# A change to a kernel

A Trainium2 kernel in raw Bass. Each change is traced through the code before it is run; then its result is given, and at the end why.

## The inputs

From the reference program:

~~~python
kernel_name = 'mk_cond_seq_d1_seqx_r4_0da689'
~~~

The reference program's inputs, by name, type and shape:

~~~text
x: float32 [16, 256, 256]
condB_t: float32 [16]
L0_cond_W1: float32 [128, 512]
L0_cond_b1: float32 [512]
L0_cond_W2: float32 [512, 512]
L0_cond_b2: float32 [512]
L0_cond_Wsc: float32 [512, 256]
L0_cond_bsc: float32 [256]
L0_cond_Wsh: float32 [512, 256]
L0_cond_bsh: float32 [256]
L0_cond_gamma: float32 [256, 256]
L0_cond_beta: float32 [256, 256]
L0_cond_W_in: float32 [256, 256]
L0_cond_b_in: float32 [256]
L0_cond_W_out: float32 [256, 256]
L0_cond_b_out: float32 [256]
~~~

## The kernel

This version passes the check below.

~~~python
from contextlib import ExitStack
import math
import numpy as np
import concourse.bass as bass
from concourse import mybir
F32 = mybir.dt.float32
BF16 = mybir.dt.bfloat16
ALU = mybir.AluOpType
ACT = mybir.ActivationFunctionType
AX = mybir.AxisListType
P = 128
B, S, D = 16, 256, 256
E = 128
H = 4 * E
C = D // P
KH = H // P
BP = 2
NP = B // BP
EPS = 1e-5
assert C == 2
GROUPS = ((0, 1), (1, 2), (2, 3), (3, 5), (5, 7), (7, NP))
CHAIN_OF_STEP = {0: 2, 1: 3, 3: 4, 5: 5}
N_WARM = 12
POOL_ONLY = (4, 6)
PRODUCTS = ["Y0", "Y1"] + [f"{layer}{p + 2 if layer == 'Y' else p}" for p in range(NP - 2) for layer in "YO"] + [f"O{NP - 2}", f"O{NP - 1}"]
ACCUMULATORS = 3
WARM_AFTER = 4
WARM_BETWEEN = 2
TURN_1 = 6.25
TURN_2 = 17.0 / 512.0
TURN_3 = 2.0 * math.pi - TURN_1 - TURN_2
ROUND = 1.5 * 2.0 ** 23
PI_BELOW = 3.1415925
COL_B1, COL_B2, COL_BSC, COL_BSH, COL_BIN, COL_BOUT = 0, KH, 2 * KH, 2 * KH + C, 2 * KH + 2 * C, 2 * KH + 3 * C
N_BIAS = 2 * KH + 4 * C
COL_FREQ, COL_TURNS, COL_PHASE = 0, 1, 2
def build(nc, x, t, w1, w2, wsc, wsh, biases, gamma, beta, w_in, w_out, enc, out):
    with ExitStack() as ctx:
        def sb(name, shape, dt=F32):
            return ctx.enter_context(nc.sbuf_tensor(name, shape, dt))
        def sem(name):
            return ctx.enter_context(nc.semaphore(name))
        x_sb = sb("x_sb", [P, NP, C, BP, S])
        act1 = sb("act1", [P, NP, C, BP, S])
        act2 = sb("act2", [P, NP, C, BP, S])
        o_sb = sb("o_sb", [P, NP, C, BP, S])
        squares = sb("squares", [P, S], BF16)
        w1_sb = sb("w1_sb", [P, H])
        w2_sb = sb("w2_sb", [P, KH, H])
        wss_sb = sb("wss_sb", [P, KH, 2, D])
        win_sb = sb("win_sb", [P, C, D])
        wout_sb = sb("wout_sb", [P, C, D])
        gamma_sb = sb("gamma_sb", [P, C, S])
        beta_sb = sb("beta_sb", [P, C, S])
        bias_sb = sb("bias_sb", [P, N_BIAS])
        enc_sb = sb("enc_sb", [P, 3])
        t_sb = sb("t_sb", [P, B])
        mean_w = sb("mean_w", [P, P])
        wsum = sb("wsum", [P, C])
        wmean = sb("wmean", [P, C])
        minus_half = sb("minus_half", [P, B])
        zeros = sb("zeros", [P, 512], BF16)
        angle = sb("angle", [P, B])
        turns = sb("turns", [P, B])
        h0 = sb("h0", [P, B])
        h1 = sb("h1", [P, KH, B])
        h2 = sb("h2", [P, KH, B])
        cond = sb("cond", [P, 2, C, B])
        mean_b = sb("mean_b", [P, 1])
        b_in_c = sb("b_in_c", [P, C])
        bn = sb("bn", [P, B, 6])
        part = sb("part", [P, B, 2])
        dev = sb("dev", [P, B])
        dev2 = sb("dev2", [P, B])
        neg_m1 = sb("neg_m1", [P, B])
        var1 = sb("var1", [P, B])
        rstd1 = sb("rstd1", [P, B])
        rowsum = sb("rowsum", [P, NP, C, BP])
        shift2 = sb("shift2", [P, NP, C, BP])
        wrow = sb("wrow", [P, NP, C, BP])
        wrow_sum = sb("wrow_sum", [P, NP, BP])
        sumsq = sb("sumsq", [P, NP, C, BP])
        sumsq_sum = sb("sumsq_sum", [P, NP, BP])
        var2 = sb("var2", [P, NP, BP])
        rstd2 = sb("rstd2", [P, NP, BP])
        big = [ctx.enter_context(nc.psum_tensor(f"big{i}", [P, C, BP * S], F32)) for i in range(ACCUMULATORS)]
        stat1 = ctx.enter_context(nc.psum_tensor("stat1", [P, 512], F32))
        stat2 = ctx.enter_context(nc.psum_tensor("stat2", [P, 512], F32))
        t_in, enc_in, w1_in, bias_in, w2_in = sem("t_in"), sem("enc_in"), sem("w1_in"), sem("bias_in"), sem("w2_in")
        wsc_in, wsh_in, win_in, wout_in = sem("wsc_in"), sem("wsh_in"), sem("win_in"), sem("wout_in")
        gamma_in, beta_in = sem("gamma_in"), sem("beta_in")
        x_in = [sem(f"x_in{p}") for p in range(NP)]
        out_done = sem("out_done")
        enc_step = sem("enc_step")
        zeros_set, consts_set = sem("zeros_set"), sem("consts_set")
        h0_ready, h1_mm, h1_ready = sem("h0_ready"), sem("h1_mm"), sem("h1_ready")
        h2_mm, h2_ready, cond_mm, cond_ready = sem("h2_mm"), sem("h2_ready"), sem("cond_mm"), sem("cond_ready")
        wsum_ready, wmean_ready = sem("wsum_ready"), sem("wmean_ready")
        mean_b_mm, mean_b_ready, b_in_c_ready = sem("mean_b_mm"), sem("mean_b_ready"), sem("b_in_c_ready")
        bn_done, part_ready = sem("bn_done"), sem("part_ready")
        mean1_mm, dev_ready, dev2_ready = sem("mean1_mm"), sem("dev_ready"), sem("dev2_ready")
        negm1_ready, var1_mm, var1_ready = sem("negm1_ready"), sem("var1_mm"), sem("var1_ready")
        rstd1_ready, centred, scaled, z1_ready = sem("rstd1_ready"), sem("centred"), sem("scaled"), sem("z1_ready")
        scaled_first, z1_first_ready = sem("scaled_first"), sem("z1_first_ready")
        act1_ready, mean2_mm, y_mm = sem("act1_ready"), sem("mean2_mm"), sem("y_mm")
        wrow_ready, wrow_sum_ready, sumsq_sum_ready = sem("wrow_ready"), sem("wrow_sum_ready"), sem("sumsq_sum_ready")
        shift2_ready, squared, var2_mm, var2_ready = sem("shift2_ready"), sem("squared"), sem("var2_mm"), sem("var2_ready")
        rstd2_ready, weighted, z2_ready, act2_ready = sem("rstd2_ready"), sem("weighted"), sem("z2_ready"), sem("act2_ready")
        o_mm, o_ready = sem("o_mm"), sem("o_ready")
        def bias_col(col, k=0):
            return bias_sb[:, col + k:col + k + 1]
        def pool_batches(p):
            return range(BP) if p in POOL_ONLY else range(1, BP)
        def pool_count(p):
            return sum(len(pool_batches(q)) for q in range(p))
        def dve_count(p):
            return BP * p - pool_count(p)
        def y_slot(p):
            return big[PRODUCTS.index(f"Y{p}") % ACCUMULATORS]
        def o_slot(p):
            return big[PRODUCTS.index(f"O{p}") % ACCUMULATORS]
        def wait_accumulator(pe, name):
            n = PRODUCTS.index(name)
            if n >= ACCUMULATORS:
                last = PRODUCTS[n - ACCUMULATORS]
                q = int(last[1:])
                if last[0] == "Y":
                    pe.wait_ge(weighted, C * BP * (q + 1))
                else:
                    pe.wait_ge(o_ready, C * (q + 1))
        block = ctx.enter_context(nc.Block())
        @block.sync
        def _(sp):
            def load_x(p):
                sp.dma_start(x_sb[:, p], x[p]).then_inc(x_in[p], 16)
            sp.dma_start(t_sb[:], t.rearrange("(a b) -> a b", a=1).to_broadcast([P, B])).then_inc(t_in, 16)
            sp.dma_start(enc_sb[:], enc).then_inc(enc_in, 16)
            sp.dma_start(bias_sb[:], biases).then_inc(bias_in, 16)
            sp.dma_start(w1_sb[:], w1).then_inc(w1_in, 16)
            sp.dma_start(w2_sb[:], w2.rearrange("(k p) n -> p k n", p=P)).then_inc(w2_in, 16)
            load_x(0)
            sp.dma_start(wss_sb[:, :, 0, :], wsc.rearrange("(k p) n -> p k n", p=P)).then_inc(wsc_in, 16)
            sp.dma_start(wss_sb[:, :, 1, :], wsh.rearrange("(k p) n -> p k n", p=P)).then_inc(wsh_in, 16)
            load_x(1)
            sp.dma_start(gamma_sb[:], gamma).then_inc(gamma_in, 16)
            sp.dma_start(beta_sb[:], beta).then_inc(beta_in, 16)
            sp.dma_start(win_sb[:], w_in.rearrange("(k p) n -> p k n", p=P)).then_inc(win_in, 16)
            load_x(2)
            load_x(3)
            sp.dma_start(wout_sb[:], w_out.rearrange("(k p) n -> p k n", p=P)).then_inc(wout_in, 16)
            for p in range(4, NP):
                load_x(p)
            for p in range(NP):
                for c in range(C):
                    sp.wait_ge(o_ready, C * p + c + 1)
                    sp.dma_start(out[p, :, c], o_sb[:, p, c]).then_inc(out_done, 16)
            sp.wait_ge(out_done, 16 * C * NP)
        @block.gpsimd
        def _(pool):
            nc.gpsimd.memset(minus_half[:], -0.5)
            nc.gpsimd.memset(mean_w[:], 1.0 / P).then_inc(consts_set, 1)
            pool.wait_ge(consts_set, 1)
            def layer1_rstd(g):
                lo, hi = BP * GROUPS[g][0], BP * GROUPS[g][1]
                pool.wait_ge(var1_ready, g + 1)
                nc.gpsimd.tensor_tensor(rstd1[:, lo:hi], var1[:, lo:hi], minus_half[:, lo:hi], ALU.pow).then_inc(rstd1_ready, 1)
            def layer1_input(p):
                if p == 0:
                    pool.wait_ge(gamma_in, 16)
                    pool.wait_ge(beta_in, 16)
                for n, b in enumerate(pool_batches(p)):
                    pool.wait_ge(centred, pool_count(p) + n + 1)
                    nc.gpsimd.tensor_tensor(act1[:, p, :, b], act1[:, p, :, b], gamma_sb[:], ALU.mult).then_inc(scaled, 1)
                for n, b in enumerate(pool_batches(p)):
                    pool.wait_ge(scaled, pool_count(p) + n + 1)
                    nc.gpsimd.tensor_tensor(act1[:, p, :, b], act1[:, p, :, b], beta_sb[:], ALU.add).then_inc(z1_ready, 1)
            def layer2_rstd(p):
                pool.wait_ge(var2_ready, p + 1)
                nc.gpsimd.tensor_tensor(rstd2[:, p], var2[:, p], minus_half[:, 0:BP], ALU.pow).then_inc(rstd2_ready, 1)
            for p in range(3):
                layer1_rstd(p)
                layer1_input(p)
            layer1_rstd(3)
            for p in range(NP):
                if CHAIN_OF_STEP.get(p + 1, 0) > 3:
                    layer1_rstd(CHAIN_OF_STEP[p + 1])
                layer2_rstd(p)
                if p + 3 < NP:
                    layer1_input(p + 3)
        @block.scalar
        def _(act):
            nc.scalar.preload_act_table_set("silu_and_others")
            act.wait_ge(enc_step, 8)
            nc.scalar.activation(h0[:], angle[:], ACT.Sin).then_inc(h0_ready, 1)
            act.wait_ge(h1_mm, 1)
            act.wait_ge(bias_in, 16)
            for k in range(KH):
                nc.scalar.activation(h1[:, k], big[0][:, 0, k * B:(k + 1) * B], ACT.Silu,
                                     bias=bias_col(COL_B1, k)).then_inc(h1_ready, 1)
            def modulated_silu(buf, p, b, c, **kw):
                i = BP * p + b
                return nc.scalar.activation(buf[:, c, b], buf[:, c, b], ACT.Silu, bias=cond[:, 1, c, i:i + 1],
                                            scale=cond[:, 0, c, i:i + 1], **kw)
            def activate1(p):
                act.wait_ge(z1_ready, pool_count(p + 1))
                act.wait_ge(z1_first_ready, dve_count(p + 1))
                for c in range(C):
                    for b in range(BP):
                        modulated_silu(act1[:, p], p, b, c,
                                       accum_out=rowsum[:, p, c, b:b + 1]).then_inc(act1_ready, 1)
            def square2(p):
                act.wait_ge(shift2_ready, p + 1)
                for c in range(C):
                    act.wait_ge(y_mm, C * p + c + 1)
                    for b in range(BP):
                        if C * BP * p + BP * c + b:
                            act.wait_ge(squared, C * BP * p + BP * c + b)
                        nc.scalar.activation(squares[:], y_slot(p)[:, c, b * S:(b + 1) * S], ACT.Square,
                                             bias=shift2[:, p, c, b:b + 1],
                                             accum_out=sumsq[:, p, c, b:b + 1]).then_inc(squared, 1)
            def activate2(p):
                for b in range(BP):
                    act.wait_ge(z2_ready, BP * p + b + 1)
                    for c in range(C):
                        modulated_silu(act2[:, p], p, b, c).then_inc(act2_ready, 1)
            act.wait_ge(cond_ready, 1)
            activate1(0)
            activate1(1)
            for p in range(NP):
                square2(p)
                if p > 0:
                    activate2(p - 1)
                if p + 2 < NP:
                    activate1(p + 2)
            activate2(NP - 1)
        @block.vector
        def _(dve):
            nc.vector.memset(zeros[:], 0.0).then_inc(zeros_set, 1)
            dve.wait_ge(t_in, 16)
            dve.wait_ge(enc_in, 16)
            nc.vector.tensor_scalar(angle[:], t_sb[:], 5000.0, enc_sb[:, COL_FREQ:COL_FREQ + 1],
                                    ALU.mult, ALU.mult).then_inc(enc_step, 1)
            dve.wait_ge(enc_step, 1)
            nc.vector.tensor_scalar(turns[:], angle[:], 1.0 / (2.0 * math.pi), enc_sb[:, COL_TURNS:COL_TURNS + 1],
                                    ALU.mult, ALU.add).then_inc(enc_step, 1)
            dve.wait_ge(enc_step, 2)
            nc.vector.tensor_scalar(turns[:], turns[:], ROUND, -ROUND, ALU.add, ALU.add).then_inc(enc_step, 1)
            for n, part_of_turn in enumerate((TURN_1, TURN_2, TURN_3)):
                dve.wait_ge(enc_step, 3 + n)
                nc.vector.scalar_tensor_tensor(angle[:], turns[:], -part_of_turn, angle[:],
                                               ALU.mult, ALU.add).then_inc(enc_step, 1)
            dve.wait_ge(enc_step, 6)
            nc.vector.tensor_scalar(angle[:], angle[:], enc_sb[:, COL_PHASE:COL_PHASE + 1], PI_BELOW,
                                    ALU.add, ALU.min).then_inc(enc_step, 1)
            dve.wait_ge(enc_step, 7)
            nc.vector.tensor_scalar(angle[:], angle[:], -PI_BELOW, None, ALU.max).then_inc(enc_step, 1)
            def stats1(p):
                dve.wait_ge(x_in[p], 16)
                for b in range(BP * p, BP * (p + 1)):
                    nc.vector.bn_stats(bn[:, b], x_sb[:, p, :, b % BP]).then_inc(bn_done, 1)
                for b in range(BP * p, BP * (p + 1)):
                    dve.wait_ge(bn_done, b + 1)
                    nc.vector.bn_aggr(part[:, b], bn[:, b]).then_inc(part_ready, 1)
            def stats1_deviation(g):
                lo, hi = BP * GROUPS[g][0], BP * GROUPS[g][1]
                dve.wait_ge(mean1_mm, g + 1)
                nc.vector.tensor_tensor(dev[:, lo:hi], part[:, lo:hi, 0], stat1[:, lo:hi], ALU.subtract).then_inc(dev_ready, 1)
                nc.vector.tensor_scalar(neg_m1[:, lo:hi], stat1[:, lo:hi], -1.0, None, ALU.mult).then_inc(negm1_ready, 1)
                dve.wait_ge(dev_ready, g + 1)
                nc.vector.tensor_tensor(dev2[:, lo:hi], dev[:, lo:hi], dev[:, lo:hi], ALU.mult).then_inc(dev2_ready, 1)
            def stats1_variance(g):
                lo, hi = BP * GROUPS[g][0], BP * GROUPS[g][1]
                dve.wait_ge(var1_mm, g + 1)
                nc.vector.tensor_scalar(var1[:, lo:hi], stat1[:, lo:hi], EPS, None, ALU.add).then_inc(var1_ready, 1)
            def group_of(p):
                return next(n for n, (lo, hi) in enumerate(GROUPS) if lo <= p < hi)
            def centre1(p):
                dve.wait_ge(rstd1_ready, group_of(p) + 1)
                dve.wait_ge(negm1_ready, group_of(p) + 1)
                for b in pool_batches(p):
                    i = BP * p + b
                    nc.vector.tensor_scalar(act1[:, p, :, b], x_sb[:, p, :, b], neg_m1[:, i:i + 1], rstd1[:, i:i + 1],
                                            ALU.add, ALU.mult).then_inc(centred, 1)
            def weigh_first(p):
                if p == 0:
                    dve.wait_ge(gamma_in, 16)
                    dve.wait_ge(beta_in, 16)
                dve.wait_ge(negm1_ready, group_of(p) + 1)
                nc.vector.scalar_tensor_tensor(act1[:, p, :, 0], x_sb[:, p, :, 0], neg_m1[:, BP * p:BP * p + 1], gamma_sb[:],
                                               ALU.add, ALU.mult).then_inc(scaled_first, 1)
                dve.wait_ge(rstd1_ready, group_of(p) + 1)
                dve.wait_ge(scaled_first, dve_count(p + 1))
                nc.vector.scalar_tensor_tensor(act1[:, p, :, 0], act1[:, p, :, 0], rstd1[:, BP * p:BP * p + 1], beta_sb[:],
                                               ALU.mult, ALU.add).then_inc(z1_first_ready, 1)
            def mean2_partial(p):
                dve.wait_ge(act1_ready, C * BP * (p + 1))
                nc.vector.tensor_tensor(wrow[:, p], rowsum[:, p], wmean[:].unsqueeze(2).to_broadcast([P, C, BP]),
                                        ALU.mult).then_inc(wrow_ready, 1)
                dve.wait_ge(wrow_ready, p + 1)
                nc.vector.tensor_tensor(wrow_sum[:, p], wrow[:, p, 0], wrow[:, p, 1], ALU.add).then_inc(wrow_sum_ready, 1)
            def mean_shift2(p):
                dve.wait_ge(mean2_mm, p + 1)
                nc.vector.tensor_tensor(shift2[:, p], b_in_c[:].unsqueeze(2).to_broadcast([P, C, BP]),
                                        stat2[:, 0:BP].unsqueeze(1).to_broadcast([P, C, BP]),
                                        ALU.subtract).then_inc(shift2_ready, 1)
            def variance2(p):
                dve.wait_ge(var2_mm, p + 1)
                nc.vector.tensor_scalar(var2[:, p], stat2[:, 0:BP], float(P) / (S * D), EPS,
                                        ALU.mult, ALU.add).then_inc(var2_ready, 1)
            def sum_squares2(p):
                dve.wait_ge(squared, C * BP * (p + 1))
                nc.vector.tensor_tensor(sumsq_sum[:, p], sumsq[:, p, 0], sumsq[:, p, 1], ALU.add).then_inc(sumsq_sum_ready, 1)
            def weight2(p):
                for c in range(C):
                    for b in range(BP):
                        nc.vector.scalar_tensor_tensor(act2[:, p, c, b], y_slot(p)[:, c, b * S:(b + 1) * S],
                                                       shift2[:, p, c, b:b + 1], gamma_sb[:, c],
                                                       ALU.add, ALU.mult).then_inc(weighted, 1)
            def normalise2(p):
                dve.wait_ge(rstd2_ready, p + 1)
                dve.wait_ge(weighted, C * BP * (p + 1))
                for b in range(BP):
                    nc.vector.scalar_tensor_tensor(act2[:, p, :, b], act2[:, p, :, b], rstd2[:, p, b:b + 1],
                                                   beta_sb[:], ALU.mult, ALU.add).then_inc(z2_ready, 1)
            def finish(p):
                for c in range(C):
                    dve.wait_ge(o_mm, C * p + c + 1)
                    nc.vector.scalar_tensor_tensor(o_sb[:, p, c].rearrange("q b s -> q (b s)"), o_slot(p)[:, c],
                                                   bias_col(COL_BOUT, c),
                                                   x_sb[:, p, c].rearrange("q b s -> q (b s)"),
                                                   ALU.add, ALU.add).then_inc(o_ready, 1)
            stats1(0)
            stats1_deviation(0)
            stats1_variance(0)
            dve.wait_ge(bias_in, 16)
            dve.wait_ge(h2_mm, 1)
            nc.vector.tensor_tensor(h2[:], big[1][:, 0, 0:KH * B].rearrange("p (k b) -> p k b", k=KH),
                                    bias_sb[:, COL_B2:COL_B2 + KH].unsqueeze(2).to_broadcast([P, KH, B]),
                                    ALU.add).then_inc(h2_ready, 1)
            centre1(0)
            stats1(1)
            weigh_first(0)
            stats1_deviation(1)
            dve.wait_ge(mean_b_mm, 1)
            nc.vector.tensor_scalar(mean_b[:], stat2[:, 0:1], 1.0 / C, None, ALU.mult).then_inc(mean_b_ready, 1)
            dve.wait_ge(win_in, 16)
            nc.vector.tensor_reduce(wsum[:], win_sb[:], AX.X, ALU.add).then_inc(wsum_ready, 1)
            dve.wait_ge(mean_b_ready, 1)
            nc.vector.tensor_scalar(b_in_c[:], bias_sb[:, COL_BIN:COL_BIN + C], mean_b[:, 0:1], None,
                                    ALU.subtract).then_inc(b_in_c_ready, 1)
            dve.wait_ge(wsum_ready, 1)
            nc.vector.tensor_scalar(wmean[:], wsum[:], float(P) / (S * D), None, ALU.mult).then_inc(wmean_ready, 1)
            stats1(2)
            stats1_variance(1)
            dve.wait_ge(cond_mm, 1)
            nc.vector.tensor_tensor(cond[:].rearrange("p a c b -> p (a c) b"),
                                    big[2][:, 0, 0:2 * C * B].rearrange("p (k b) -> p k b", k=2 * C),
                                    bias_sb[:, COL_BSC:COL_BSC + 2 * C].unsqueeze(2).to_broadcast([P, 2 * C, B]),
                                    ALU.add).then_inc(cond_ready, 1)
            stats1_deviation(2)
            centre1(1)
            weigh_first(1)
            dve.wait_ge(wmean_ready, 1)
            dve.wait_ge(b_in_c_ready, 1)
            mean2_partial(0)
            stats1(3)
            stats1_variance(2)
            mean_shift2(0)
            stats1(4)
            centre1(2)
            mean2_partial(1)
            weigh_first(2)
            mean_shift2(1)
            stats1_deviation(3)
            sum_squares2(0)
            stats1(5)
            weight2(0)
            stats1_variance(3)
            variance2(0)
            mean2_partial(2)
            centre1(3)
            normalise2(0)
            mean_shift2(2)
            sum_squares2(1)
            weigh_first(3)
            weight2(1)
            centre1(4)
            variance2(1)
            mean2_partial(3)
            stats1(6)
            normalise2(1)
            mean_shift2(3)
            stats1_deviation(4)
            sum_squares2(2)
            weight2(2)
            stats1_variance(4)
            variance2(2)
            finish(0)
            stats1(7)
            mean2_partial(4)
            centre1(5)
            weigh_first(5)
            normalise2(2)
            sum_squares2(3)
            weight2(3)
            for p in range(4, NP):
                mean_shift2(p)
                if CHAIN_OF_STEP.get(p):
                    stats1_deviation(CHAIN_OF_STEP[p])
                finish(p - 3)
                if CHAIN_OF_STEP.get(p):
                    stats1_variance(CHAIN_OF_STEP[p])
                variance2(p - 1)
                if p + 2 < NP:
                    centre1(p + 2)
                    if p + 2 not in POOL_ONLY:
                        weigh_first(p + 2)
                if p + 1 < NP:
                    mean2_partial(p + 1)
                normalise2(p - 1)
                sum_squares2(p)
                weight2(p)
            variance2(NP - 1)
            finish(NP - 3)
            normalise2(NP - 1)
            finish(NP - 2)
            finish(NP - 1)
        @block.tensor
        def _(pe):
            def warm(n):
                for _ in range(n):
                    nc.tensor.matmul(big[2][:, 1], zeros[:, 0:P], zeros[:], start=True, stop=True)
            def mean1(g):
                lo, hi = BP * GROUPS[g][0], BP * GROUPS[g][1]
                if g > 0:
                    pe.wait_ge(var1_ready, g)
                pe.wait_ge(part_ready, hi)
                nc.tensor.matmul(stat1[:, lo:hi], mean_w[:], part[:, lo:hi, 0], start=True, stop=True).then_inc(mean1_mm, 1)
            def variance1(g):
                lo, hi = BP * GROUPS[g][0], BP * GROUPS[g][1]
                pe.wait_ge(negm1_ready, g + 1)
                pe.wait_ge(dev2_ready, g + 1)
                nc.tensor.matmul(stat1[:, lo:hi], mean_w[:], part[:, lo:hi, 1], start=True, stop=False)
                nc.tensor.matmul(stat1[:, lo:hi], mean_w[:], dev2[:, lo:hi], start=False, stop=True).then_inc(var1_mm, 1)
            def product(acc, w, act_in, c, chunk_wait=None):
                for k in range(C):
                    if chunk_wait is not None:
                        chunk_wait(k)
                    mm = nc.tensor.matmul(acc[:, c], w[:, k, c * P:(c + 1) * P],
                                          act_in[:, k].rearrange("p b s -> p (b s)"),
                                          start=(k == 0), stop=(k == C - 1))
                return mm
            def mean2(p):
                pe.wait_ge(wrow_sum_ready, p + 1)
                if p == 0:
                    pe.wait_ge(mean_b_ready, 1)
                elif p == 1:
                    pe.wait_ge(shift2_ready, 1)
                else:
                    pe.wait_ge(var2_ready, p - 1)
                nc.tensor.matmul(stat2[:, 0:BP], mean_w[:], wrow_sum[:, p], start=True, stop=True).then_inc(mean2_mm, 1)
            def variance2(p):
                if p < NP - 1:
                    pe.wait_ge(shift2_ready, p + 2)
                else:
                    pe.wait_ge(var2_ready, p)
                pe.wait_ge(sumsq_sum_ready, p + 1)
                nc.tensor.matmul(stat2[:, 0:BP], mean_w[:], sumsq_sum[:, p], start=True, stop=True).then_inc(var2_mm, 1)
            def layer2(p, c):
                if c == 0:
                    wait_accumulator(pe, f"O{p}")
                    pe.wait_ge(act2_ready, C * BP * (p + 1))
                    if p == 0:
                        pe.wait_ge(wout_in, 16)
                product(o_slot(p), wout_sb, act2[:, p], c).then_inc(o_mm, 1)
            pe.wait_ge(zeros_set, 1)
            warm(N_WARM)
            pe.wait_ge(h0_ready, 1)
            pe.wait_ge(w1_in, 16)
            for n in range(KH):
                mm = nc.tensor.matmul(big[0][:, 0, n * B:(n + 1) * B], w1_sb[:, n * P:(n + 1) * P], h0[:], start=True, stop=True)
            mm.then_inc(h1_mm, 1)
            warm(4)
            pe.wait_ge(h1_ready, KH)
            pe.wait_ge(w2_in, 16)
            pe.wait_ge(consts_set, 1)
            for n in range(KH):
                for k in range(KH):
                    mm = nc.tensor.matmul(big[1][:, 0, n * B:(n + 1) * B], w2_sb[:, k, n * P:(n + 1) * P], h1[:, k],
                                          start=(k == 0), stop=(k == KH - 1))
                warm(WARM_BETWEEN)
                if n == 1:
                    mean1(0)
                if n == 2:
                    variance1(0)
            mm.then_inc(h2_mm, 1)
            pe.wait_ge(bias_in, 16)
            for c in range(C):
                mm = nc.tensor.matmul(stat2[:, 0:1], mean_w[:], bias_col(COL_BIN, c), start=(c == 0), stop=(c == C - 1))
            mm.then_inc(mean_b_mm, 1)
            warm(2)
            pe.wait_ge(h2_ready, 1)
            pe.wait_ge(wsc_in, 16)
            pe.wait_ge(wsh_in, 16)
            for n in range(2 * C):
                for k in range(KH):
                    mm = nc.tensor.matmul(big[2][:, 0, n * B:(n + 1) * B], wss_sb[:, k, n // C, (n % C) * P:(n % C + 1) * P],
                                          h2[:, k], start=(k == 0), stop=(k == KH - 1))
                if n < 2 * C - 1:
                    warm(WARM_BETWEEN)
                if n == 1:
                    mean1(1)
                if n == 2:
                    variance1(1)
            mm.then_inc(cond_mm, 1)
            warm(WARM_AFTER)
            pe.wait_ge(win_in, 16)
            mean1(2)
            pe.wait_ge(cond_ready, 1)
            for p in range(NP):
                wait_accumulator(pe, f"Y{p}")
                product(y_slot(p), win_sb, act1[:, p], 0,
                        lambda k: pe.wait_ge(act1_ready, C * BP * p + BP * (k + 1))).then_inc(y_mm, 1)
                if p == 0:
                    variance1(2)
                elif CHAIN_OF_STEP.get(p):
                    mean1(CHAIN_OF_STEP[p])
                mean2(p)
                product(y_slot(p), win_sb, act1[:, p], 1).then_inc(y_mm, 1)
                if p > 0 and CHAIN_OF_STEP.get(p):
                    variance1(CHAIN_OF_STEP[p])
                if p > 0:
                    variance2(p - 1)
                if p >= 2:
                    layer2(p - 2, 0)
                    if p == NP - 1:
                        variance2(p)
                    layer2(p - 2, 1)
            for p in range(NP - 2, NP):
                layer2(p, 0)
                layer2(p, 1)
def kernel(x, condB_t, L0_cond_W1, L0_cond_b1, L0_cond_W2, L0_cond_b2, L0_cond_Wsc, L0_cond_bsc, L0_cond_Wsh,
           L0_cond_bsh, L0_cond_gamma, L0_cond_beta, L0_cond_W_in, L0_cond_b_in, L0_cond_W_out, L0_cond_b_out):
    import concourse.bacc as bacc
    from concourse.bass_utils import run_bass_kernel_spmd
    def cols(a):
        return np.asarray(a).reshape(-1, P).T
    def features_first(a):
        return np.ascontiguousarray(np.asarray(a).T.reshape(C, P, S).transpose(1, 0, 2))
    half = E // 2
    freqs = np.exp(np.arange(half, dtype=np.float32) * np.float32(-math.log(10000.0) / (half - 1)))
    enc = np.zeros((P, 3), np.float32)
    enc[:, COL_FREQ] = np.tile(freqs, 2)
    enc[half:, COL_TURNS] = 0.25
    enc[half:, COL_PHASE] = math.pi / 2
    arrays = {
        "x": np.ascontiguousarray(np.asarray(x).reshape(NP, BP, S, C, P).transpose(0, 4, 3, 1, 2)),
        "t": np.ascontiguousarray(condB_t),
        "w1": np.ascontiguousarray(L0_cond_W1),
        "w2": np.ascontiguousarray(L0_cond_W2),
        "wsc": np.ascontiguousarray(L0_cond_Wsc),
        "wsh": np.ascontiguousarray(L0_cond_Wsh),
        "biases": np.ascontiguousarray(np.concatenate(
            [cols(a) for a in (L0_cond_b1, L0_cond_b2, L0_cond_bsc, L0_cond_bsh, L0_cond_b_in, L0_cond_b_out)], axis=1)),
        "gamma": features_first(L0_cond_gamma),
        "beta": features_first(L0_cond_beta),
        "w_in": np.ascontiguousarray(L0_cond_W_in),
        "w_out": np.ascontiguousarray(L0_cond_W_out),
        "enc": enc,
    }
    nc = bacc.Bacc("TRN2", target_bir_lowering=False, num_devices=1)
    args = {n: nc.dram_tensor(f"{n}_dram", a.shape, mybir.dt.from_np(a.dtype), kind="ExternalInput").ap()
            for n, a in arrays.items()}
    out = nc.dram_tensor("out_dram", (NP, P, C, BP, S), F32, kind="ExternalOutput").ap()
    build(nc, out=out, **args)
    r = run_bass_kernel_spmd(nc, [{f"{n}_dram": a for n, a in arrays.items()}], core_ids=[0])
    got = r.results[0]["out_dram"]
    return np.ascontiguousarray(got.transpose(0, 3, 4, 2, 1)).reshape(B, S, D)
~~~

## The check

Each version is built for the chip and then run in the instruction-level simulator with its race detector on. The run must end, and the outputs must be finite and agree with the reference within bounds. A version can fail by a data race, a semaphore race, a deadlock, NaN or inf, wrong values, a read of memory that it has not written, or a refusal by the build. The simulator fills memory that was never written with NaN and refuses most reads of bytes that still belong to an earlier tile. The race detector takes semaphore waits and drains, with what follows from them, as order. Queue order serves between TensorE's matmuls and transposes, except in the row-tile case below; on another engine it does not order a compute instruction's write after an earlier compute instruction's read, whatever the distance. It also counts as data races, when nothing orders them, two engines on one PSUM bank and 32-partition quadrant, reads included; two matmuls from different row tiles of one tiling mode into one bank and quadrant; and two Pool instructions in which different Q7 cores both read or both write the same 16 partitions, the cores being counted from each operand's start partition. A wait on an engine's compute instruction covers its earlier compute instructions. Most reads of SBUF or PSUM bytes last written under another tensor's name are refused, padding included.

## Change 1, to the kernel above

~~~diff
--- before.py
+++ after.py
@@ -21,7 +21,7 @@
 GROUPS = ((0, 1), (1, 2), (2, 3), (3, 5), (5, 7), (7, NP))
 CHAIN_OF_STEP = {0: 2, 1: 3, 3: 4, 5: 5}
 N_WARM = 12
-POOL_ONLY = (4, 6)
+POOL_ONLY = (4, 5)
 PRODUCTS = ["Y0", "Y1"] + [f"{layer}{p + 2 if layer == 'Y' else p}" for p in range(NP - 2) for layer in "YO"] + [f"O{NP - 2}", f"O{NP - 1}"]
 ACCUMULATORS = 3
 WARM_AFTER = 4
@@ -128,6 +128,8 @@
                     pe.wait_ge(weighted, C * BP * (q + 1))
                 else:
                     pe.wait_ge(o_ready, C * (q + 1))
+        pieces = [(p, c, b, n) for p in range(NP) for c in range(C)
+                  for b, n in (((0, BP),) if (p, c) != (NP - 1, C - 1) else tuple((b, 1) for b in range(BP)))]
         block = ctx.enter_context(nc.Block())
         @block.sync
         def _(sp):
@@ -150,11 +152,10 @@
             sp.dma_start(wout_sb[:], w_out.rearrange("(k p) n -> p k n", p=P)).then_inc(wout_in, 16)
             for p in range(4, NP):
                 load_x(p)
-            for p in range(NP):
-                for c in range(C):
-                    sp.wait_ge(o_ready, C * p + c + 1)
-                    sp.dma_start(out[p, :, c], o_sb[:, p, c]).then_inc(out_done, 16)
-            sp.wait_ge(out_done, 16 * C * NP)
+            for n_done, (p, c, b, n) in enumerate(pieces):
+                sp.wait_ge(o_ready, n_done + 1)
+                sp.dma_start(out[p, :, c, b:b + n], o_sb[:, p, c, b:b + n]).then_inc(out_done, 16)
+            sp.wait_ge(out_done, 16 * len(pieces))
         @block.gpsimd
         def _(pool):
             nc.gpsimd.memset(minus_half[:], -0.5)
@@ -180,11 +181,12 @@
             for p in range(3):
                 layer1_rstd(p)
                 layer1_input(p)
-            layer1_rstd(3)
             for p in range(NP):
                 if CHAIN_OF_STEP.get(p + 1, 0) > 3:
                     layer1_rstd(CHAIN_OF_STEP[p + 1])
                 layer2_rstd(p)
+                if p == 0:
+                    layer1_rstd(3)
                 if p + 3 < NP:
                     layer1_input(p + 3)
         @block.scalar
@@ -323,12 +325,13 @@
                     nc.vector.scalar_tensor_tensor(act2[:, p, :, b], act2[:, p, :, b], rstd2[:, p, b:b + 1],
                                                    beta_sb[:], ALU.mult, ALU.add).then_inc(z2_ready, 1)
             def finish(p):
-                for c in range(C):
-                    dve.wait_ge(o_mm, C * p + c + 1)
-                    nc.vector.scalar_tensor_tensor(o_sb[:, p, c].rearrange("q b s -> q (b s)"), o_slot(p)[:, c],
-                                                   bias_col(COL_BOUT, c),
-                                                   x_sb[:, p, c].rearrange("q b s -> q (b s)"),
-                                                   ALU.add, ALU.add).then_inc(o_ready, 1)
+                for n_done, (q, c, b, n) in enumerate(pieces):
+                    if q == p:
+                        dve.wait_ge(o_mm, n_done + 1)
+                        nc.vector.scalar_tensor_tensor(o_sb[:, p, c, b:b + n].rearrange("q b s -> q (b s)"),
+                                                       o_slot(p)[:, c, b * S:(b + n) * S], bias_col(COL_BOUT, c),
+                                                       x_sb[:, p, c, b:b + n].rearrange("q b s -> q (b s)"),
+                                                       ALU.add, ALU.add).then_inc(o_ready, 1)
             stats1(0)
             stats1_deviation(0)
             stats1_variance(0)
@@ -378,8 +381,8 @@
             stats1_variance(3)
             variance2(0)
             mean2_partial(2)
+            normalise2(0)
             centre1(3)
-            normalise2(0)
             mean_shift2(2)
             sum_squares2(1)
             weigh_first(3)
@@ -399,12 +402,13 @@
             stats1(7)
             mean2_partial(4)
             centre1(5)
-            weigh_first(5)
+            sum_squares2(3)
             normalise2(2)
-            sum_squares2(3)
+            mean_shift2(4)
             weight2(3)
             for p in range(4, NP):
-                mean_shift2(p)
+                if p > 4:
+                    mean_shift2(p)
                 if CHAIN_OF_STEP.get(p):
                     stats1_deviation(CHAIN_OF_STEP[p])
                 finish(p - 3)
@@ -417,12 +421,16 @@
                         weigh_first(p + 2)
                 if p + 1 < NP:
                     mean2_partial(p + 1)
-                normalise2(p - 1)
-                sum_squares2(p)
+                if p < NP - 1:
+                    normalise2(p - 1)
+                    sum_squares2(p)
+                else:
+                    sum_squares2(p)
+                    normalise2(p - 1)
+                    variance2(p)
                 weight2(p)
-            variance2(NP - 1)
+            normalise2(NP - 1)
             finish(NP - 3)
-            normalise2(NP - 1)
             finish(NP - 2)
             finish(NP - 1)
         @block.tensor
@@ -442,12 +450,13 @@
                 pe.wait_ge(dev2_ready, g + 1)
                 nc.tensor.matmul(stat1[:, lo:hi], mean_w[:], part[:, lo:hi, 1], start=True, stop=False)
                 nc.tensor.matmul(stat1[:, lo:hi], mean_w[:], dev2[:, lo:hi], start=False, stop=True).then_inc(var1_mm, 1)
-            def product(acc, w, act_in, c, chunk_wait=None):
+            def product(acc, w, act_in, c, chunk_wait=None, batches=(0, BP)):
+                b, n = batches
                 for k in range(C):
                     if chunk_wait is not None:
                         chunk_wait(k)
-                    mm = nc.tensor.matmul(acc[:, c], w[:, k, c * P:(c + 1) * P],
-                                          act_in[:, k].rearrange("p b s -> p (b s)"),
+                    mm = nc.tensor.matmul(acc[:, c, b * S:(b + n) * S], w[:, k, c * P:(c + 1) * P],
+                                          act_in[:, k, b:b + n].rearrange("p b s -> p (b s)"),
                                           start=(k == 0), stop=(k == C - 1))
                 return mm
             def mean2(p):
@@ -472,7 +481,9 @@
                     pe.wait_ge(act2_ready, C * BP * (p + 1))
                     if p == 0:
                         pe.wait_ge(wout_in, 16)
-                product(o_slot(p), wout_sb, act2[:, p], c).then_inc(o_mm, 1)
+                for q, c_piece, b, n in pieces:
+                    if (q, c_piece) == (p, c):
+                        product(o_slot(p), wout_sb, act2[:, p], c, batches=(b, n)).then_inc(o_mm, 1)
             pe.wait_ge(zeros_set, 1)
             warm(N_WARM)
             pe.wait_ge(h0_ready, 1)
~~~

### Trace

1. The hunks in order.
- `POOL_ONLY` (4, 6) to (4, 5): changes `pool_count`, `dve_count`, the counts on `centred`, `scaled`, `z1_ready`, `scaled_first`, `z1_first_ready`.
- New `pieces`: 16 (p, c) entries, with (7, 1) split into b=0 and b=1, 17 in all.
- Sync: stores follow `pieces`; waits on `o_ready`, `out_done` to 16·17.
- Pool: `layer1_rstd(3)` moves behind `layer2_rstd(0)`.
- `finish`: one instruction per piece, waits `o_mm >= n_done + 1`, reads a column range of `o_slot(p)[:, c]`.
- DVE: `normalise2(0)` and `centre1(3)` swap.
- DVE: `weigh_first(5)` removed, `sum_squares2(3)` earlier, `mean_shift2(4)` moved before `weight2(3)`.
- DVE, p=7: `sum_squares2(7)`, `normalise2(6)`, `variance2(7)`, `weight2(7)`; tail is `normalise2(7)`, `finish(5..7)`.
- `product` takes `batches`; `layer2` issues one group and one `o_mm` increment per piece.

2. The split pieces and the PSUM bank. `big` is `[P, C, BP * S]` in F32, so `acc[:, c]` is 512 values, 2048 bytes per partition, one bank's worth. PRODUCTS runs Y0 Y1 Y2 O0 Y3 O1 Y4 O2 Y5 O3 Y6 O4 Y7 O5 O6 O7; O7 has index 15, slot `big[0]`. The pieces end: n_done 14 = (7,0,0,2), 15 = (7,1,0,1), 16 = (7,1,1,1).
PE in `layer2(7, 1)`: two matmuls into `big[0][:, 1, 0:256]`, the second raising `o_mm` to 16; then two matmuls into `big[0][:, 1, 256:512]`, the second raising it to 17. No wait stands between the groups, since the waits in `layer2` are under `if c == 0:`.
DVE in `finish(7)`: piece 15 does `dve.wait_ge(o_mm, 16)` and reads `o_slot(7)[:, 1, 0:256]` on all 128 partitions.
Is that read ordered against the PE writes of piece 16? The wait for 16 covers the matmuls of piece 15 and earlier ones only. PE does not wait for `o_ready` 16 before piece 16, and no later PE instruction exists. Three `big` tensors of 4 KiB and two `stat` tensors of 2 KiB add up to the 16 KiB of a partition, so each `[:, c]` lies on exactly one bank. The Trainium skill, "PSUM — Partial Sum Buffer", states that two engines on one bank and quadrant collide even at disjoint columns, and that guarding must go by bank and quadrant. The check counts this pair as a data race. The DVE read of columns 0..255 and the PE write of columns 256..511 are unordered in one bank, on all four quadrants.

3. Values in that bank. `start=True` of piece 16 clears the written-bits of the bank, not its data, and the group of piece 15 is complete by then, matmuls finishing in program order. Values would be right; the fault of step 2 is the collision alone.

4. `o_ready` and `out_done`. For p<7, n_done + 1 = 2p + c + 1, equal to the old count. `wait_accumulator` uses `C * (q + 1)` for q at most 4 (O6 after Y7, O7 at index 15 after index 12 = Y7?). Checking: index 12 is Y7, 13 O5, 14 O6, 15 O7. O7 follows Y7 (`weighted` 32), O6 follows O4 (`o_ready` 10), O5 follows Y6 (`weighted` 28). All counts lie before the split. The final wait is 272 for 17 stores. No mismatch.

5. `POOL_ONLY`. Pool batches per p: 1,1,1,1,2,2,1,1; `pool_count` 0,1,2,3,4,6,8,9,10; `dve_count` 0,1,2,3,4,4,4,5,6. `weigh_first` now runs for 0,1,2,3, then 6 (loop p=4) and 7 (loop p=5): waits `scaled_first` 1,2,3,4,5,6, met by its own increments. `centre1(5)` writes both batches, `centred` 7 and 8; Pool's `layer1_input(5)` waits 7 and 8. `activate1(6)` waits `z1_ready` 9 and `z1_first_ready` 5. Every `act1` batch has one writer, and the counts agree.

6. Moved `layer1_rstd(3)`. Pool: `layer2_rstd(0)` needs `var2_ready` 1, then `layer1_rstd(3)` needs `var1_ready` 4; DVE issues `stats1_variance(3)` and `variance2(0)` before `normalise2(0)` and `centre1(3)`. `normalise2(0)` waits `rstd2_ready` 1, `centre1(3)` waits `rstd1_ready` 4, and `layer1_input(3)` follows on Pool. `layer1_rstd(4)` comes at p=2 and (5) at p=4, so `rstd1_ready` still counts groups in order. No cycle forms here.

7. `mean_shift2(4)` before `weight2(3)`. It waits `mean2_mm` 5. PE at p=4: `wait_accumulator("Y4")`, index 6, follows O0, `o_ready` 2, from `finish(0)`, issued earlier. `mean2(4)` needs `wrow_sum_ready` 5 (`mean2_partial(4)`, earlier) and `var2_ready` 3 (`variance2(2)`, earlier). Before it, PE p=3 runs `layer2(1, ·)`: O1 index 5 follows Y2, `weighted` 12, and `act2_ready` 8 from `activate2(1)`, after `normalise2(1)`; both earlier. `weight2(3)` is first needed by Y5? Index 8 follows O1; Y3 (index 4) is followed by O2 (index 7), at the end of p=4, after `mean2(4)`. No deadlock. The next write of `stat2`, `variance2(3)`, waits `shift2_ready` 5, which orders it after the read.
`sum_squares2(3)` waits `squared` 16 before `normalise2(2)`; ACT issues `square2(3)` after `activate2(1)` and `activate1(4)`, and `activate2(2)` comes later. `weight2(3)` still follows that wait, keeping ACT and DVE apart on Y3's banks, and `shift2[:, 3]` is covered through `square2(3)`.

8. The p=7 order. `sum_squares2(7)` waits `squared` 32; `square2(7)` follows `activate2(5)`, needing `normalise2(5)` from loop p=6, and `y_mm` 16, whose matmuls precede PE's `variance2(6)`. DVE `variance2(7)` waits `var2_mm` 8. PE: `variance2(6)`, `layer2(5, 0)` (`weighted` 28, `act2_ready` 24), then `variance2(7)` (`var2_ready` 7, `sumsq_sum_ready` 8), all supplied earlier on DVE. `weight2(7)` is behind the `squared` 32 wait. In the tail `normalise2(7)` waits `rstd2_ready` 8 and `weighted` 32; `layer2(6, 0)` needs `o_ready` 10 from `finish(4)` in loop p=7. `finish(5)` after `normalise2(7)` blocks nothing, as its slot `big[1]` is not reused. The tail completes.

9. Operands. `act_in[:, k, b:b + 1]` and the `o_sb`, `x_sb` slices are contiguous per partition, 256 columns, merged as `(b s)`; the DMA sides match in shape. The `finish` instruction has one PSUM input. The build has no ground here to refuse.

10. Weighing. Counts, order and operands close in steps 4 to 9. The one fault is step 2: the DVE read of `big[0][:, 1, 0:256]` after `o_mm` 16 against PE's unguarded write of columns 256..511 in the same bank. No semaphore orders the pair on any schedule, so the forecast is a data race by PSUM bank conflict at the last output piece.

Verdict before the run: it fails with a data race (chance of passing: 5 in 100).

### Result

The version failed with a data race.

~~~text
PsumBankConflict: PSUM bank conflict (core 0): DVE READ(big0) and the earlier PE WRITE(big0) both use PSUM bank 1, partitions 0-31, and nothing orders them: the earlier instruction is PE instruction #174 and engine DVE is only synchronized with PE instructions through #172.
Prior Instruction I-1025 :  PE Matmult out=[dt.float32@big0_set+768:[[1024, 128], [1, 256]]] in=[dt.float32@act2_set+7936:[[8192, 128], [1, 256]], dt.float32@wout_sb_set+384:[[512, 128], [1, 128]]] start_tensor_calc=False stop_tensor_calc=True tile_size=(128, 128) tile_position=(0, 0)  update:S[o_mm]++1
Current Instruction I-742 : DVE TensorScalarPtr wait:S[o_mm]>=16 out=[dt.float32@o_sb_set+7680:[[8192, 128], [1, 256]]] in=[dt.float32@big0_set+512:[[1024, 128], [1, 256]], dt.float32@bias_sb_set+15:[[16, 128], [1, 1]], dt.float32@x_sb_set+7680:[[8192, 128], [1, 256]]] op0=AluOpType.add reverse0=False op1=AluOpType.add reverse1=False apply_transpose=False is_tensor_scalar_addr=False is_scalar_tensor_tensor=True is_tensor_tensor_scan=False negate_second_output=False  update:S[o_ready]++1
~~~

## Trying a fix

Step 2 found this fault. PE #174, writing `big0_set+768` (512 + 256), is the second matmul of the last piece; the DVE read at `+512` waits for `o_mm` 16, hence #172. The idle bank of `stat1` separates the halves and keeps their overlap.

~~~diff
--- before.py
+++ after.py
@@ -330,5 +330,6 @@
                         dve.wait_ge(o_mm, n_done + 1)
                         nc.vector.scalar_tensor_tensor(o_sb[:, p, c, b:b + n].rearrange("q b s -> q (b s)"),
-                                                       o_slot(p)[:, c, b * S:(b + n) * S], bias_col(COL_BOUT, c),
+                                                       stat1[:, b * S:(b + n) * S] if b else o_slot(p)[:, c, b * S:(b + n) * S],
+                                                       bias_col(COL_BOUT, c),
                                                        x_sb[:, p, c, b:b + n].rearrange("q b s -> q (b s)"),
                                                        ALU.add, ALU.add).then_inc(o_ready, 1)
@@ -456,5 +457,6 @@
                     if chunk_wait is not None:
                         chunk_wait(k)
-                    mm = nc.tensor.matmul(acc[:, c, b * S:(b + n) * S], w[:, k, c * P:(c + 1) * P],
+                    mm = nc.tensor.matmul(stat1[:, b * S:(b + n) * S] if b else acc[:, c, b * S:(b + n) * S],
+                                          w[:, k, c * P:(c + 1) * P],
                                           act_in[:, k, b:b + n].rearrange("p b s -> p (b s)"),
                                           start=(k == 0), stop=(k == C - 1))
@@ -484,4 +486,6 @@
                 for q, c_piece, b, n in pieces:
                     if (q, c_piece) == (p, c):
+                        if b:
+                            pe.wait_ge(var1_ready, len(GROUPS))
                         product(o_slot(p), wout_sb, act2[:, p], c, batches=(b, n)).then_inc(o_mm, 1)
             pe.wait_ge(zeros_set, 1)
~~~

Only the last piece has nonzero `b`, so it alone moves to `stat1[:, 256:512]`, while DVE reads `big[0]`. The PE wait for `var1_ready` 6 covers every earlier DVE read of `stat1`; `stats1_variance(5)` supplies it at p=5, before the tail, so no cycle forms. DVE reads the moved half after `o_mm` 17. No PSUM is added and the store counts stay. The failure came near the end, so little remains for it to hide. Chance of passing: 94 in 100.

The patched version passed the check.

The pass confirms that no unordered pair remains in the simulated run; the patched version was not run on a chip. The patch cures the fault: the halves lie in different banks, so reading the first may still overlap computing the second, and nothing of the change is given up. The wait for `var1_ready` 6 states the order that the reuse of `stat1` needs, but adds none: `layer2(7, 0)` already waits for `act2_ready` 32, which `activate2(7)` completes after waiting for `z2_ready` 16 from `normalise2(7)`, and DVE issues that after `stats1_variance(5)`. No run left the wait out. The code shows no other place to mend.

## Why change 1 failed

The rule that decides, from the check and the Trainium skill's "PSUM — Partial Sum Buffer": two engines on one bank and quadrant must be ordered, even at disjoint columns.

Before the change, (7, 1) was one product and one read. The wait for `o_mm` 16 then covered the last matmul into that bank.

A chip is exposed too: by that page, an overlap raises `PSUM_COLLISION` (status 1004) and the reader mostly gets wrong data; whether the two overlap in time on a chip is not run.

The trace in hindsight. Step 2 decided it, naming the pair the message reports. Its inference from the 16 KiB total that each `[:, c]` fills one bank agrees with the message for `big0`, second half.

Step 4's "O6 after Y7" is false: O6 (index 14) follows O4 (index 11), `o_ready` 10; the step corrects this itself. Step 8's "all supplied earlier on DVE" is false for `act2_ready` 24, which the scalar engine raises in `activate2(5)`. Step 5's "Every `act1` batch has one writer" is false as worded: each batch has one path, but a Pool batch is written by `centre1`, twice by `layer1_input` and then by `activate1`, with semaphore waits between them.

The patched version keeps the reorderings and `POOL_ONLY = (4, 5)` of steps 5 to 8, so the check finds no fault in them.

To carry over. When a matmul output is split into column pieces with a semaphore increment each, work out the PSUM bank of every piece: a reader on another engine that waits only for the first piece can collide with the matmuls of the next if both lie in one bank and quadrant, unless another wait orders the two.
